# A change to a kernel

A Trainium2 kernel in Tile for eight cores. Each change is traced through the code before it is run; then its result is given, and at the end why.

## The inputs

From the reference program:

~~~python
kernel_name = 'mk_seq_postln_d1_jaxref_r8_39c0b5'
~~~

The reference program's inputs, by name, type and shape, before any split over the cores:

~~~text
L0_attn_x: bfloat16 [1, 2048, 128]
L0_attn_W_dq: bfloat16 [64, 128]
L0_attn_W_uq: bfloat16 [128, 64]
L0_attn_W_dkv: bfloat16 [64, 128]
L0_attn_W_uk: bfloat16 [128, 64]
L0_attn_W_uv: bfloat16 [128, 64]
L0_attn_W_o: bfloat16 [128, 128]
L0_ffn_w_router: bfloat16 [128, 8]
L0_ffn_wi: bfloat16 [8, 128, 512]
L0_ffn_wo: bfloat16 [8, 512, 128]
~~~

## The kernel

This version passes the check below.

~~~python
from concourse import mybir
import concourse.bass as bass
F32 = mybir.dt.float32
BF = mybir.dt.bfloat16
F16 = mybir.dt.float16
I32 = mybir.dt.int32
U32 = mybir.dt.uint32
ALU = mybir.AluOpType
AF = mybir.ActivationFunctionType
AX = mybir.AxisListType
ET = mybir.EngineType
RG = [list(range(8))]
SCALE = 8.0 ** -0.5
EPS = 1e-5
CAP = 80.0
HEAD = 155.0
TOP = 212.0
def input_shard_spec():
    return {"L0_attn_W_o": (("core_a", "core_b", "hbm"), None)}
def exchange(tc, o, i, **k):
    with tc.collective(replica_groups=RG, shared_outs=[o], sems=1) as cc:
        (r,) = cc.sems
        inc = cc.remote_dma_broadcast_einops(o, i, remote_sem=r, **k)
        cc.wait_inc(r, inc, acquire=[o])
def kernel(tc, ins, outs):
    nc = tc.nc
    with tc.sbuf_pool(name="const", bufs=1) as cp, tc.sbuf_pool(name="work", bufs=1) as wp, \
            tc.psum_pool(name="ps", bufs=1) as ps:
        with tc.manual_schedule(engines={ET.PE, ET.Activation, ET.DVE}):
            body(tc, nc, ins, outs[0], cp, wp, ps)
def body(tc, nc, ins, out, cp, wp, ps):
    x = ins["L0_attn_x"]
    V_, A_, T_, G_ = nc.vector, nc.scalar, nc.tensor, nc.gpsimd
    def sb(shape, dt, name):
        return cp.tile(shape, dt, name=name)
    def tmp(shape, dt, name, bufs=2):
        return wp.tile(shape, dt, name=name, tag=name, bufs=bufs)
    cnt = [0]
    def bank(i):
        return ps.tile([128, 512], F32, name=f"bank{i}", tag=f"bank{i}", bufs=1, offset=2048 * i)
    def pair():
        i = cnt[0] % 3
        cnt[0] += 1
        return i
    def stile():
        i = pair()
        return ps.tile([128, 2, 512], F32, name=f"pair{i}", tag=f"pair{i}", bufs=1, offset=4096 * i)
    def stwo():
        i = pair()
        return bank(2 * i), bank(2 * i + 1)
    def mtile():
        return bank(7)
    iop = sb([128, 1], I32, "iop")
    ioc = sb([128, 128], F32, "ioc")
    wuq = sb([128, 64], BF, "wuq")
    wuk = sb([128, 64], BF, "wuk")
    wuv = sb([128, 64], BF, "wuv")
    wdq = sb([64, 128], BF, "wdq")
    wdkv = sb([64, 128], BF, "wdkv")
    wo_s = sb([16, 128], BF, "wo_s")
    xt = sb([128, 2, 8, 128], BF, "xt")
    warm = sb([128, 128], BF, "warm")
    A_.preload_act_table_set("natural_log_exp_and_others")
    nc.sync.dma_start(out=wuq[:], in_=ins["L0_attn_W_uq"][:, :])
    nc.sync.dma_start(out=wuk[:], in_=ins["L0_attn_W_uk"][:, :])
    nc.sync.dma_start(out=wdq[:], in_=ins["L0_attn_W_dq"][:, :])
    nc.sync.dma_start(out=wdkv[:], in_=ins["L0_attn_W_dkv"][:, :])
    for hf in range(2):
        nc.sync.dma_start(out=xt[:, hf], in_=x[0, 1024 * hf:1024 * hf + 1024, :].rearrange("(p j) c -> p j c", j=8))
    V_.memset(warm[:], 0.5)
    G_.iota(iop[:], [[0, 1]], base=0, channel_multiplier=1)
    G_.iota(ioc[:], [[1, 128]], base=0, channel_multiplier=0, allow_small_or_imprecise_dtypes=True)
    G_.dma_start(out=wo_s[:], in_=ins["L0_attn_W_o"][:, :])
    G_.dma_start(out=wuv[:], in_=ins["L0_attn_W_uv"][:, :])
    pid_v = V_.partition_id()
    pid_g = G_.partition_id()
    pid_s = nc.sync.partition_id()
    iopf = sb([128, 1], F32, "iopf")
    V_.tensor_copy(iopf[:], iop[:])
    idf = sb([128, 128], F32, "idf")
    V_.tensor_scalar(idf[:], ioc[:], iopf[:, 0:1], None, ALU.is_equal)
    idb = sb([128, 128], BF, "idb")
    V_.tensor_copy(idb[:], idf[:])
    PH = sb([128, 4, 32], F16, "PH")
    PL = sb([128, 4, 32], F16, "PL")
    G_.memset(PH[:], 0.0)
    G_.memset(PL[:], 0.0)
    wdqs = sb([64, 16], F32, "wdqs")
    G_.tensor_copy(wdqs[:], wdq[:, bass.ds(pid_g * 16, 16)])
    wdkv32 = sb([64, 128], F32, "wdkv32")
    G_.tensor_copy(wdkv32[:], wdkv[:])
    CP = sb([128, 4, 4, 128], F16, "CP")
    G_.memset(CP[:, 1], 0.0)
    V = sb([128, 16, 2, 17], F32, "V")
    VB = sb([128, 16, 2, 17], BF, "VB")
    G_.memset(V[:, :, :, 8:16], 0.0)
    G_.memset(V[:, :, :, 16:17], 1.0)
    G_.memset(VB[:, :, :, 16:17], 1.0)
    qmi = sb([128, 1], I32, "qmi")
    V_.tensor_single_scalar(qmi[:], iop[:], 31, ALU.bitwise_and)
    qm = sb([128, 1], F32, "qm")
    V_.tensor_copy(qm[:], qmi[:])
    row0 = sb([128, 1], F32, "row0")
    t0 = sb([128, 1], F32, "t0")
    t1 = sb([128, 1], F32, "t1")
    mnk = sb([128, 1], F32, "mnk")
    mnq = sb([128, 1], F32, "mnq")
    idh = sb([128, 128], F16, "idh")
    hkm = sb([128, 2, 128], F16, "hkm")
    hm = sb([128, 2], F32, "hm")
    hbi = sb([128, 1], I32, "hbi")
    hb = sb([128, 1], F32, "hb")
    WSC = bank(6)
    def keep_warm(n, cols=512, dst=None):
        for _ in range(n):
            T_.matmul((WSC if dst is None else dst)[:, 0:cols], warm[:],
                      warm[:].unsqueeze(1).to_broadcast([128, cols // 128, 128]), start=True, stop=True)
    keep_warm(5)
    keep_warm(1, 128)
    m = mtile()
    T_.matmul(m[0:64, 0:128], wuq[:], idb[:], start=True, stop=True)
    T_.matmul(m[0:64, 128:192], wuq[:], wuk[:], start=True, stop=True)
    keep_warm(2)
    U = sb([64, 64], F32, "U")
    V_.tensor_copy(U[:], m[0:64, 128:192])
    uqs = sb([64, 16], BF, "uqs")
    V_.tensor_copy(uqs[:], m[0:64, bass.ds(pid_v * 16, 16)])
    V_.tensor_single_scalar(row0[:], qm[:], 0.0, ALU.is_equal)
    V_.tensor_single_scalar(t0[:], qm[:], 9.0, ALU.is_ge)
    V_.tensor_single_scalar(t1[:], qm[:], 17.0, ALU.is_ge)
    V_.tensor_single_scalar(hbi[:], iop[:], 5, ALU.logical_shift_right)
    V_.tensor_single_scalar(mnq[:], t1[:], -1.0, ALU.mult)
    V_.tensor_sub(mnk[:], t1[:], t0[:])
    V_.tensor_copy(hb[:], hbi[:])
    w = mtile()
    T_.matmul(w[0:64, 64:80], U[:], wdqs[:], start=True, stop=True)
    T_.matmul(w[:, 0:16], wdq[:], uqs[:], start=True, stop=True)
    keep_warm(1)
    kv = sb([64, 16], F32, "kv")
    V_.tensor_copy(kv[:], w[0:64, 64:80])
    V_.tensor_add(mnk[:], mnk[:], row0[:])
    for h in range(2):
        V_.tensor_single_scalar(hm[:, h:h + 1], hb[:], float(h), ALU.is_equal)
    V_.tensor_copy(idh[:], idf[:])
    T_.matmul(w[:, 16:32], wdkv32[:], kv[:], start=True, stop=True)
    w4 = w[:, 0:32].rearrange("p (g d) -> p g d", g=4).unsqueeze(2).to_broadcast([128, 4, 3, 8])
    PH4 = PH[:, :, 1:25].rearrange("p g (a d) -> p g a d", a=3)
    PL4 = PL[:, :, 1:25].rearrange("p g (a d) -> p g a d", a=3)
    V_.tensor_copy(PH4, w4)
    V_.tensor_tensor(PL4, w4, PH4, ALU.subtract)
    xT = sb([128, 2048], BF, "xT")
    def transpose_x(g, dst):
        hf, lo = g // 2, 64 * (g % 2)
        sv = dst.rearrange("c (p j) -> c j p", j=8)
        for j in range(8):
            T_.matmul(sv[:, j, :], xt[lo:lo + 64, hf, j, :], idb[lo:lo + 64, lo:lo + 64], start=True, stop=True)
    QA = sb([128, 2048], F16, "QA")
    KA = sb([128, 2048], F16, "KA")
    WT = {0: PH, 1: PL}
    def project(dst, qk, G):
        cols = slice(512 * G, 512 * G + 512)
        for n in range(2):
            for par in range(2):
                T_.matmul(dst[64 * par:64 * par + 64, :],
                          WT[n][:, 2 * qk:2 * qk + 2, :].rearrange("p h c -> p (h c)"), xT[:, cols],
                          start=n == 0, stop=n == 1)
    kxs = []
    def norm_a(blocks, nv):
        nb = len(blocks)
        for n_, blk in enumerate(blocks):
            T_.matmul(nv[:, 32 * n_:32 * n_ + 32], xT[:, 128 * blk:128 * blk + 128], PH[:, :, 1:9],
                      start=True, stop=True)
        sq = tmp([128, 8, 32], F32, "sq")
        return sq, nb
    def norm_b(sq, nb):
        n2 = tmp([128, 4, nb], F32, f"n2{nb}")
        V_.reduce_sum(n2[:].rearrange("p g b -> p b g"), sq[:, 0:nb].rearrange("p b (g d) -> p b g d", g=4), axis=AX.X)
        return n2
    def norm_c(n2, nb, nv):
        T_.matmul(nv[0:2 * nb, 256:384], n2[:, 2:4, :].rearrange("p h b -> p (h b)"), idf[:], start=True, stop=True)
        km = tmp([16, 1], F32, "km")
        V_.reduce_max(km[0:2 * nb], nv[0:2 * nb, 256:384], axis=AX.X)
        return km
    def norm_d(km, nb, nv):
        T_.matmul(nv[:, 384:384 + 2 * nb], km[0:2 * nb, 0:1].to_broadcast([2 * nb, 128]), idf[0:2 * nb, 0:2 * nb],
                  start=True, stop=True)
        kx = sb([128, 2], F32, f"kx{len(kxs)}")
        V_.reduce_max(kx[:], nv[:, 384:384 + 2 * nb].rearrange("p (h b) -> p h b", h=2), axis=AX.X)
        if kxs:
            V_.tensor_tensor(kx[:], kx[:], kxs[-1][:], ALU.max)
        kxs.append(kx)
    def norm_e(n2, nb):
        b9 = tmp([128, 8, 2], F32, "b9")
        V_.scalar_tensor_tensor(b9[:, 0:nb], n2[:, 0:2, :].rearrange("p h b -> p b h"), 9.05,
                                kxs[-1][:].unsqueeze(1).to_broadcast([128, nb, 2]), ALU.mult, ALU.mult)
        bi = tmp([128, 8, 2], I32, "bi")
        V_.tensor_single_scalar(bi[:, 0:nb], b9[:, 0:nb].bitcast(I32), 1, ALU.logical_shift_right)
        bs = tmp([128, 8, 2], I32, "bs")
        V_.tensor_single_scalar(bs[:, 0:nb], bi[:, 0:nb], 0x1FC00000, ALU.add)
        return bs
    def sample(G, hq, dst):
        for i in range(1 if G == 0 else 0, 4):
            T_.matmul(dst[:, 128 * i:128 * i + 128], hq[:, 128 * i:128 * i + 128], hkm[:, :, 0:64],
                      start=True, stop=True)
    def sample0(hq, dst):
        T_.matmul(dst[:, 0:256], hq[:, 0:128], hkm[:].rearrange("p h k -> p (h k)"), start=True, stop=True)
        for h in range(2):
            T_.matmul(dst[:, 128 * h:128 * h + 128], idb[:], negm[:], start=False, stop=True, skip_group_check=True)
    def ref_max(cm, dst, i0):
        V_.reduce_max(cm[:, i0:4].rearrange("p i h -> p (i h)"),
                      dst[:, 128 * i0:512].rearrange("p (i h k) -> p (i h) k", i=4 - i0, h=2), axis=AX.X)
    def ref_place(G, cm, bs, b0):
        i0 = 1 if G == 0 else 0
        cr = tmp([128, 4, 2], F32, "cr")
        V_.scalar_tensor_tensor(cr[:, i0:4], bs[:].bitcast(F32)[:, b0 + i0:b0 + 4, :], -3 * (TOP + HEAD), cm[:, i0:4],
                                ALU.add, ALU.max)
        if i0:
            V_.tensor_copy(cr[:, 0, :], cm[:, 0, :])
        V_.tensor_scalar(CP[:, G].rearrange("p i (a h z) -> p i a h z", a=2, h=2)[:, :, :, :, 0],
                         cr[:].unsqueeze(2).to_broadcast([128, 4, 2, 2]), -1.0 / 3, -HEAD, ALU.mult, ALU.add)
    def place_ref(G, dst):
        for i in range(4):
            T_.matmul(dst[:, 128 * i:128 * i + 128], CP[:, G, i, :], idh[:], start=False, stop=True,
                      skip_group_check=True)
    def low(dst, hi, mn, src):
        V_.scalar_tensor_tensor(dst, hi, mn[:, 0:1], src, ALU.mult, ALU.add)
    def hik(dst, src, act):
        if act:
            A_.activation(dst, src, AF.Identity, bias=row0[:, 0:1])
        else:
            V_.tensor_scalar(dst, src, row0[:, 0:1], None, ALU.add)
    def hiq(dst, src, act):
        if act:
            A_.activation(dst, src, AF.Copy)
        else:
            V_.tensor_copy(dst, src)
    def qc(G):
        return slice(512 * G, 512 * G + 512)
    WVh = sb([128, 16], F16, "WVh")
    WVl = sb([128, 16], F16, "WVl")
    woT = sb([128, 16], BF, "woT")
    kvv = sb([64, 16], F32, "kvv")
    def value_weights_a(m):
        T_.matmul(m[:, 0:16], wo_s[:], idb[0:16, 0:16], start=True, stop=True)
        A_.activation(woT[:], m[:, 0:16], AF.Copy)
    def value_weights_b(m):
        T_.matmul(m[0:64, 16:32], wuv[:], woT[:], start=True, stop=True)
        A_.activation(kvv[:], m[0:64, 16:32], AF.Copy)
    def value_weights_c(m):
        T_.matmul(m[:, 32:48], wdkv32[:], kvv[:], start=True, stop=True)
        A_.activation(WVh[:], m[:, 32:48], AF.Copy)
        V_.tensor_tensor(WVl[:], m[:, 32:48], WVh[:], ALU.subtract)
    negm = sb([128, 128], BF, "negm")
    negT = sb([128, 128], BF, "negT")
    hk0 = sb([128, 512], F16, "hk0")
    hk1 = sb([128, 512], F16, "hk1")
    hq0 = sb([128, 512], F16, "hq0")
    hq1 = sb([128, 512], F16, "hq1")
    bk0, bq1, bx0, bx1, bk1, bw = bank(0), bank(1), bank(2), bank(3), bank(4), bank(5)
    transpose_x(0, bx0[:])
    transpose_x(1, bx1[:])
    value_weights_a(bw)
    A_.activation(xT[:, 0:512], bx0[:], AF.Copy)
    V_.tensor_copy(xT[:, 512:1024], bx1[:])
    nv = WSC
    project(bk0[:], 1, 0)
    sq, nb = norm_a(range(8), nv)
    A_.activation(sq[:].rearrange("p b c -> p (b c)"), nv[:, 0:256], AF.Square)
    n2 = norm_b(sq, 8)
    project(bq1[:], 0, 1)
    for h in range(2):
        A_.activation(hkm[:, h, :], bk0[:, 0:128], AF.Copy, scale=hm[:, h:h + 1])
    hik(hk0[:], bk0[:], True)
    hiq(hq1[:], bq1[:], False)
    km = norm_c(n2, 8, nv)
    ms = mtile()
    sample(1, hq1, ms[:])
    norm_d(km, 8, nv)
    cm1 = tmp([128, 4, 2], F32, "cm")
    ref_max(cm1, ms, 0)
    bs = norm_e(n2, 8)
    ref_place(1, cm1, bs, 4)
    keep_warm(2, dst=bk1)
    value_weights_b(bw)
    keep_warm(2, dst=bk1)
    bx2, bx3 = bank(2), bank(3)
    transpose_x(2, bx2[:])
    transpose_x(3, bx3[:])
    A_.activation(xT[:, 1024:1536], bx2[:], AF.Copy)
    A_.activation(xT[:, 1536:2048], bx3[:], AF.Copy)
    keep_warm(2, dst=bk1)
    low(KA[:, qc(0)], hk0[:], mnk, bk0[:])
    place_ref(1, bq1[:])
    low(QA[:, qc(1)], hq1[:], mnq, bq1[:])
    value_weights_c(bw)
    project(bk1[:], 1, 1)
    hik(hk1[:], bk1[:], True)
    sel = sb([128, 18], F32, "sel")
    mT = sb([128, 128], F32, "mT")
    W15 = sb([128, 15, 128], BF, "W15")
    Wp = sb([128, 8, 128], BF, "Wp")
    onesb = sb([128, 128], BF, "onesb")
    epst = sb([128, 1], F32, "epst")
    wr = sb([128, 8], BF, "wr")
    wr32 = sb([128, 8], F32, "wr32")
    wrc = sb([128, 8], F32, "wrc")
    cen = sb([128, 128], F32, "cen")
    xo = sb([128, 2, 128], BF, "xo")
    wi = sb([128, 8, 512], BF, "wi")
    wo = sb([128, 8, 4, 128], BF, "wo")
    nc.sync.dma_start(out=xo[:], in_=x[0, :, :].rearrange("(T p r) c -> p T r c", T=2, r=8)[:, :, bass.ds(pid_s, 1), :])
    nc.sync.dma_start(out=wr[:], in_=ins["L0_ffn_w_router"][:, :])
    for hh in range(2):
        nc.sync.dma_start(out=wi[:, 4 * hh:4 * hh + 4, :],
                          in_=ins["L0_ffn_wi"][4 * hh:4 * hh + 4].rearrange("e h f -> h e f"))
        nc.sync.dma_start(out=wo[:, 4 * hh:4 * hh + 4, :, :],
                          in_=ins["L0_ffn_wo"][4 * hh:4 * hh + 4].rearrange("e (p f) h -> p e f h", f=4))
    G_.memset(CP[:, 0], 0.0)
    G_.tensor_scalar(mT[:], ioc[:], iopf[:, 0:1], None, ALU.is_ge)
    G_.memset(CP[:, 2:4], 0.0)
    G_.memset(epst[:], EPS)
    strict = sb([128, 128], BF, "strict")
    G_.tensor_scalar(strict[:], ioc[:], iopf[:, 0:1], None, ALU.is_gt)
    G_.tensor_copy(W15[:, 0:8, :], strict[:].unsqueeze(1).to_broadcast([128, 8, 128]))
    incl = sb([128, 128], BF, "incl")
    G_.tensor_copy(incl[:], mT[:])
    G_.tensor_copy(W15[:, 8:15, :], incl[:].unsqueeze(1).to_broadcast([128, 7, 128]))
    G_.tensor_copy(Wp[:].rearrange("p s q -> p (s q)"),
                   W15[:].rearrange("p s q -> p (s q)")[:, bass.ds(pid_g * 128, 1024)])
    G_.memset(onesb[:], 1.0)
    G_.tensor_copy(wr32[:], wr[:])
    G_.tensor_single_scalar(cen[:], idf[:], 1.0 / 128, ALU.subtract)
    tgt = sb([128, 1], F32, "tgt")
    def consts():
        V_.tensor_scalar(hbi[:], iop[:], 5, 1, ALU.logical_shift_right, ALU.bitwise_and)
        V_.tensor_copy(hb[:], hbi[:])
        V_.tensor_single_scalar(tgt[:], qm[:], 8.0, ALU.is_ge)
        V_.scalar_tensor_tensor(qm[:], tgt[:], -8.0, qm[:], ALU.mult, ALU.add)
        V_.scalar_tensor_tensor(tgt[:], hb[:], 9.0, qm[:], ALU.mult, ALU.add)
        V_.scalar_tensor_tensor(tgt[:], t1[:], -100.0, tgt[:], ALU.mult, ALU.add)
        V_.tensor_scalar(sel[:], ioc[:, 0:18], tgt[:, 0:1], None, ALU.is_equal)
    def router_const():
        m = mtile()
        T_.matmul(m[:, 0:8], cen[:], wr32[:], start=True, stop=True)
        V_.tensor_copy(wrc[:], m[:, 0:8])
    def values(b0, nb, m=None):
        m = mtile() if m is None else m
        for n_ in range(nb):
            blk = b0 + n_
            for n, W_ in enumerate((WVh, WVl)):
                T_.matmul(m[:, 16 * n_:16 * n_ + 16], xT[:, 128 * blk:128 * blk + 128], W_[:], start=n == 0, stop=n == 1)
        V_.tensor_copy(V[:, b0:b0 + nb, :, 0:8], m[:, 0:16 * nb].rearrange("p (b h d) -> p b h d", b=nb, h=2))
        G_.tensor_copy(VB[:, b0:b0 + nb, :, 0:8], V[:, b0:b0 + nb, :, 0:8])
        G_.tensor_tensor(VB[:, b0:b0 + nb, :, 8:16], V[:, b0:b0 + nb, :, 0:8], VB[:, b0:b0 + nb, :, 0:8], ALU.subtract)
    st = {}
    def late_q1(G):
        m = mtile()
        hq_ = tmp([128, 512], F16, "hql", 2)
        project(m[:], 0, G)
        hiq(hq_[:], m[:], False)
        st["hq%d" % G] = hq_
    def late_q2(G):
        m = mtile()
        project(m[:], 0, G)
        place_ref(G, m[:])
        low(QA[:, qc(G)], st["hq%d" % G][:], mnq, m[:])
    def late_k(G):
        m = mtile()
        hk_ = tmp([128, 512], F16, "hkl", 1)
        project(m[:], 1, G)
        hik(hk_[:], m[:], False)
        low(KA[:, qc(G)], hk_[:], mnk, m[:])
    def late_sample(G, bs_, b0):
        cm = tmp([128, 4, 2], F32, "cm")
        m = mtile()
        sample(G, st["hq%d" % G], m[:])
        ref_max(cm, m, 1 if G == 0 else 0)
        if G == 0:
            st["cm0"] = cm
        else:
            ref_place(G, cm, st["bs"] if bs_ is None else bs_, b0)
    def group0_sample0():
        m = mtile()
        sample0(st["hq0"], m)
        cm = st["cm0"]
        V_.reduce_max(cm[:, 0, :], m[:, 0:256].rearrange("p (h k) -> p h k", h=2), axis=AX.X)
        ref_place(0, cm, bs, 0)
    def key1():
        low(KA[:, qc(1)], hk1[:], mnk, bk1[:])
        V_.tensor_scalar(negm[:], ioc[:], iopf[:, 0:1], -1e30, ALU.is_gt, ALU.mult)
        V_.tensor_scalar(negT[:], ioc[:], iopf[:, 0:1], -1e30, ALU.is_lt, ALU.mult)
    def late_norm_a():
        m = WSC
        sq, nb = norm_a(range(8, 16), m[:])
        nqk = tmp([128, 256], F32, "nqk")
        V_.tensor_copy(nqk[:], m[:, 0:256])
        G_.tensor_tensor(sq[:].rearrange("p b c -> p (b c)"), nqk[:], nqk[:], ALU.mult)
        st["sq2"] = sq
    def late_norm_c():
        st["n2"] = norm_b(st["sq2"], 8)
        st["km"] = norm_c(st["n2"], 8, WSC)
    def late_norm_d():
        norm_d(st["km"], 8, WSC)
        st["bs"] = norm_e(st["n2"], 8)
        st["yt"] = bank(6)
        V_.memset(st["yt"][:], 0.0)
    def units(G):
        full = [[[(j, 0, 512, 0)], [(j + 1, 0, 512, 0)]] for j in range(0, 4 * G, 2)]
        return full + [[[(4 * G, 0, 512, 0)], [(4 * G + 1, 128, 384, 0)]],
                       [[(4 * G + 2, 256, 256, 0), (4 * G + 3, 384, 128, 256)]]]
    def scores(G, unit):
        ts = [stile() for _ in unit]
        for t, tile_ in zip(ts, unit):
            for (j, off, wdt, col) in tile_:
                for h in range(2):
                    r = 32 * (2 * (j % 2) * (len(tile_) == 1) + h)
                    T_.matmul(t[:, h, col:col + wdt], KA[r:r + 32, 128 * j:128 * j + 128],
                              QA[r:r + 32, 512 * G + off:512 * G + off + wdt], start=True, stop=True)
                if j == 0 and G == 0:
                    for h in range(2):
                        T_.matmul(t[:, h, 0:128], idb[:], negT[:], start=False, stop=True, skip_group_check=True)
        Ps = []
        for t, tile_ in zip(ts, unit):
            wtot = sum(c[2] for c in tile_)
            P = tmp([128, 2, 512], F32, "P", 9)
            A_.activation(P[:, :, 0:wtot], t[:, :, 0:wtot], AF.Exp, scale=SCALE)
            Ps.append(P)
        return Ps
    def mask(G, unit, Ps, last):
        for P, tile_ in zip(Ps, unit):
            for (j, off, wdt, col) in tile_:
                if j >= 4 * G and j > 0:
                    (V_ if last else G_).tensor_tensor(P[:, :, col:col + 128], P[:, :, col:col + 128],
                                                       mT[:].unsqueeze(1).to_broadcast([128, 2, 128]), ALU.mult)
    def halves(Ps):
        out_ = []
        for n_, P in enumerate(Ps):
            Lo = tmp([128, 2, 512], BF, "Lo", 6)
            (G_, V_)[n_].tensor_tensor(Lo[:], P[:], P[:].bitcast(BF)[:, :, 1::2], ALU.subtract)
            out_.append(Lo)
        return out_
    def pv(G, unit, Ps, Ls):
        yt = st["yt"]
        if Ls is None:
            for P, tile_ in zip(Ps, unit):
                for (j, off, wdt, col) in tile_:
                    for h in range(2):
                        r = 32 * (2 * (j % 2) + h)
                        T_.matmul(yt[r:r + 17, off:off + wdt], V[:, j, h, :], P[:, h, col:col + wdt],
                                  start=j < 2, stop=j >= 4 * G + 2)
            return
        for n_ in range(2):
            for P, Lo, tile_ in zip(Ps, Ls, unit):
                (j, off, wdt, col), = tile_
                for h in range(2):
                    r = 32 * (2 * (j % 2) + h)
                    src = Lo[:, h, :] if n_ else P[:].bitcast(BF)[:, h, 1::2]
                    T_.matmul(yt[r:r + 17, :], VB[:, j, h, :], src, start=j < 2 and n_ == 0, stop=False)
    Y = sb([128, 2, 8, 16], F32, "Y")
    def finish_a(G, last):
        ysb = tmp([128, 512], F32, "ysb")
        yt = st["yt"]
        if last:
            A_.activation(ysb[:], yt[:], AF.Copy)
        else:
            V_.tensor_copy(ysb[:], yt[:])
        if G == 1:
            V_.memset(yt[64:128, 0:128], 0.0)
        st["ysb"] = ysb
    def finish_b(G):
        b = G % 2
        ysb = st["ysb"]
        m = mtile()
        mv = m[:, 0:144].rearrange("p (s c) -> p s c", s=8)
        yv = ysb[:].rearrange("p (t s) -> p s t", s=8)
        for a in range(2):
            for S in range(8):
                p0 = 64 * b + 32 * a
                T_.matmul(mv[p0:p0 + 32, S, :], yv[:, S, 32 * a:32 * a + 32], sel[:], start=True, stop=True)
        rng = slice(64 * b, 64 * b + 64)
        mvh = mv[rng].rearrange("p s (h c) -> p s h c", h=2)
        rec = tmp([128, 8, 2], F32, "rec")
        V_.reciprocal(rec[rng], mvh[:, :, :, 8])
        yn = tmp([128, 8, 16], F32, "yn")
        V_.tensor_tensor(yn[rng].rearrange("p s (h d) -> p s h d", h=2), mvh[:, :, :, 0:8],
                         rec[rng].unsqueeze(3).to_broadcast([64, 8, 2, 8]), ALU.mult)
        exchange(tc, Y[rng, G // 2], yn[rng], rearrange="R p S c -> S p R c")
    def ln_stats(z, name):
        s6 = tmp([128, 6], F32, name + "s")
        V_.bn_stats(s6[:], z)
        mv = tmp([128, 2], F32, name + "m")
        V_.bn_aggr(mv[:], s6[:])
        lnv = tmp([128, 1], F32, name + "l")
        A_.activation(lnv[:], mv[:, 1:2], AF.Ln, bias=epst[:, 0:1])
        r = tmp([128, 1], F32, name + "r")
        A_.activation(r[:], lnv[:], AF.Exp, scale=-0.5)
        return mv, r
    def ln_apply(dst, z, mv, r):
        V_.tensor_scalar(dst, z, mv[:, 0:1], r[:, 0:1], ALU.subtract, ALU.mult)
    x1 = sb([128, 2, 128], F32, "x1")
    OUT = sb([128, 2, 128], BF, "OUT")
    ALLO = sb([128, 2, 8, 128], BF, "ALLO")
    mo = [dict(), dict()]
    def moe_z(T):
        z = tmp([128, 128], F32, "z")
        V_.tensor_add(z[:], Y[:, T].rearrange("p r c -> p (r c)"), xo[:, T, :])
        m = mtile()
        T_.matmul(m[:, 0:128], z[:], idf[:], start=True, stop=True)
        mo[T].update(z=z, zm=m)
    def moe_zT(T):
        zT = tmp([128, 128], F32, "zT")
        V_.tensor_copy(zT[:], mo[T]["zm"][:, 0:128])
        m = mtile()
        T_.matmul(m[:, 0:8], zT[:], wrc[:], start=True, stop=True)
        lg = tmp([128, 8], F32, "lg")
        V_.tensor_copy(lg[:], m[:, 0:8])
        mo[T]["lgs"] = lg
        mo[T]["lnm"], mo[T]["lnr"] = ln_stats(mo[T]["z"][:], "ln1")
    def moe_route(T):
        lg = mo[T]["lgs"]
        mx = tmp([128, 8], F32, "mx")
        ix = tmp([128, 8], U32, "ix")
        V_.max_with_indices(mx[:], ix[:], lg[:])
        ixf = tmp([128, 2], F32, "ixf")
        V_.tensor_copy(ixf[:], ix[:, 0:2])
        mk = tmp([128, 2, 8], BF, "mk")
        V_.tensor_tensor(mk[:], ioc[:, 0:8].unsqueeze(1).to_broadcast([128, 2, 8]),
                         ixf[:].unsqueeze(2).to_broadcast([128, 2, 8]), ALU.is_equal)
        MA = tmp([128, 8, 16], BF, "MA")
        exchange(tc, MA[:], mk[:].rearrange("p k e -> p (k e)"), repeat="R p c -> S p R c")
        ln_apply(x1[:, T, :], mo[T]["z"][:], mo[T]["lnm"], mo[T]["lnr"])
        m = mtile()
        T_.matmul(m[:, 0:128], x1[:, T, :], idf[:], start=True, stop=True)
        xTb = tmp([128, 128], BF, "xTb")
        if T == 1:
            A_.activation(xTb[:], m[:, 0:128], AF.Copy)
        else:
            V_.tensor_copy(xTb[:], m[:, 0:128])
        mo[T].update(MA=MA, mk=mk, mx=mx, xTb=xTb)
    def moe_gates(T):
        mx, mk, r = mo[T]["mx"], mo[T]["mk"], mo[T]["lnr"]
        nmx = tmp([128, 1], F32, "nmx")
        V_.tensor_scalar(nmx[:], mx[:, 0:1], r[:, 0:1], -1.0, ALU.mult, ALU.mult)
        ex = tmp([128, 8], F32, "ex")
        sm = tmp([128, 1], F32, "sm")
        A_.activation(ex[:], mx[:], AF.Exp, bias=nmx[:, 0:1], scale=r[:, 0:1], accum_out=sm[:])
        rs = tmp([128, 1], F32, "rs")
        V_.reciprocal(rs[:], sm[:])
        gt = tmp([128, 2], F32, "gt")
        V_.tensor_scalar(gt[:], ex[:, 0:2], rs[:, 0:1], None, ALU.mult)
        gm = tmp([128, 2, 8], F32, "gm")
        V_.tensor_tensor(gm[:], mk[:], gt[:].unsqueeze(2).to_broadcast([128, 2, 8]), ALU.mult)
        mo[T]["gm"] = gm
    def moe_pos(T):
        MA, gm = mo[T]["MA"], mo[T]["gm"]
        pos = mtile()
        for k in range(8):
            T_.matmul(pos[:, 0:16], Wp[:, k, :], MA[:, 7 - k, :], start=k == 0, stop=False)
        for k in range(8):
            T_.matmul(pos[:, 8:16], onesb[:], MA[:, k, 0:8], start=False, stop=k == 7)
        cb2 = tmp([128, 16], F32, "cb2")
        V_.scalar_tensor_tensor(cb2[:], pos[:, 0:16], CAP, gm[:].rearrange("p k e -> p (k e)"), ALU.is_lt, ALU.mult)
        cb = tmp([128, 8], F32, "cb")
        V_.tensor_add(cb[:], cb2[:, 0:8], cb2[:, 8:16])
        mo[T]["cb"] = cb
    def ffn_in(T, e, hp, act):
        for f in range(4):
            T_.matmul(hp[:, 128 * f:128 * f + 128], wi[:, e, f::4], mo[T]["xTb"][:], start=True, stop=True)
        hT = tmp([128, 512], BF, "hT", 6)
        if act:
            A_.activation(hT[:], hp, AF.Relu)
        else:
            V_.tensor_relu(hT[:], hp)
        mo[T]["h%d" % e] = hT
    def ffn_out(T, e, o):
        hT = mo[T]["h%d" % e]
        for f in range(4):
            T_.matmul(o, hT[:, 128 * f:128 * f + 128], wo[:, e, f, :], start=f == 0, stop=f == 3)
    def combine(T, e, o):
        if e == 0:
            mo[T]["acc"] = tmp([128, 128], F32, "acc")
        acc = mo[T]["acc"]
        V_.scalar_tensor_tensor(acc[:], o, mo[T]["cb"][:, e:e + 1], x1[:, T, :] if e == 0 else acc[:], ALU.mult, ALU.add)
    def moe_end(T):
        acc = mo[T]["acc"]
        mv, r = ln_stats(acc[:], "ln2")
        ln_apply(OUT[:, T, :], acc[:], mv, r)
        exchange(tc, ALLO[:, T], OUT[:, T, :], repeat="R p c -> S p R c")
        nc.sync.dma_start(out=out[0, 1024 * T:1024 * T + 1024, :].rearrange("(p r) c -> p (r c)", r=8),
                          in_=ALLO[:, T].rearrange("p r c -> p (r c)"))
    def ffn0_in(e):
        m = mtile()
        ffn_in(0, e, m[:], False)
    def ffn0_out(*es):
        m = mtile()
        for n_, e in enumerate(es):
            ffn_out(0, e, m[:, 128 * n_:128 * n_ + 128])
        for n_, e in enumerate(es):
            combine(0, e, m[:, 128 * n_:128 * n_ + 128])
    def L(f, *a):
        return lambda: f(*a)
    steps = [(G, u) for G in (1, 0, 2, 3) for u in units(G)]
    fills = {
        0: ([late_norm_a, key1, L(values, 0, 8)], [L(late_q1, 0)]),
        1: ([lambda: keep_warm(3, dst=mtile()), late_norm_c, L(late_sample, 0, bs, 0)], [late_norm_d, group0_sample0]),
        2: ([L(late_q2, 0)], [L(late_q1, 2)]),
        3: ([L(late_sample, 2, None, 0)], [L(late_k, 2)]),
        4: ([L(late_q2, 2)], [L(values, 8, 8), consts]),
        5: ([router_const], []),
        6: ([L(finish_b, 1)], [L(late_q1, 3)]),
        7: ([L(late_sample, 3, None, 4)], [L(late_k, 3)]),
        8: ([L(finish_b, 0)], [L(late_q2, 3)]),
        10: ([L(moe_z, 0)], [L(moe_zT, 0)]),
        11: ([L(moe_route, 0)], [L(moe_gates, 0)]),
        12: ([L(ffn0_in, 0)], [L(ffn0_in, 1)]),
        13: ([L(moe_pos, 0)], [L(ffn0_out, 0, 1)]),
        14: ([L(finish_b, 2)], [L(ffn0_in, 2)]),
        15: ([L(ffn0_in, 3)], [L(ffn0_out, 2, 3)]),
        16: ([L(ffn0_in, 4)], [L(ffn0_in, 5)]),
        17: ([L(ffn0_out, 4, 5)], [L(ffn0_in, 6)]),
        18: ([L(ffn0_in, 7)], [L(ffn0_out, 6, 7)]),
    }
    N = len(steps)
    split = {1, 7, 9, 13, 15, 17}
    Pq, Lq = {}, {}
    nxt = 0
    for k in range(N + 2):
        if k < N:
            Pq[k] = scores(*steps[k])
        if 0 < k <= N:
            p = k - 1
            mask(*steps[p], Pq[p], p >= N - 2)
            Lq[p] = halves(Pq[p]) if p in split else None
        for f in fills.get(k, ([], []))[0]:
            f()
        while nxt < N and nxt + (3 if nxt in split else 2) <= k:
            G, u = steps[nxt]
            pv(G, u, Pq.pop(nxt), Lq.pop(nxt))
            nxt += 1
            if nxt == N or steps[nxt][0] != G:
                finish_a(G, nxt == N)
        for f in fills.get(k, ([], []))[1]:
            f()
    finish_b(3)
    moe_end(0)
    keep_warm(6, dst=st["yt"])
    moe_z(1)
    moe_zT(1)
    moe_route(1)
    moe_gates(1)
    Oa, Ob = stwo()
    hp = [b_[:] for b_ in stwo() + stwo()]
    def o1(e):
        return (Oa if e < 4 else Ob)[:, 128 * (e % 4):128 * (e % 4) + 128]
    for e in range(4):
        ffn_in(1, e, hp[e], e % 2 == 0)
    ffn_out(1, 0, o1(0))
    ffn_out(1, 1, o1(1))
    ffn_in(1, 4, hp[0], True)
    ffn_in(1, 5, hp[1], False)
    ffn_out(1, 2, o1(2))
    ffn_out(1, 3, o1(3))
    ffn_in(1, 6, hp[2], True)
    ffn_in(1, 7, hp[3], False)
    moe_pos(1)
    for e in range(4, 8):
        ffn_out(1, e, o1(e))
    cb = mo[1]["cb"]
    tt = sb([128, 5, 128], F32, "tt")
    for e in range(3):
        A_.activation(tt[:, e, :], o1(e), AF.Copy, scale=cb[:, e:e + 1])
    V_.scalar_tensor_tensor(tt[:, 3, :], o1(3), cb[:, 3:4], x1[:, 1, :], ALU.mult, ALU.add)
    V_.tensor_scalar(tt[:, 4, :], o1(4), cb[:, 4:5], None, ALU.mult)
    V_.scalar_tensor_tensor(tt[:, 3, :], o1(5), cb[:, 5:6], tt[:, 3, :], ALU.mult, ALU.add)
    V_.scalar_tensor_tensor(tt[:, 4, :], o1(6), cb[:, 6:7], tt[:, 4, :], ALU.mult, ALU.add)
    V_.scalar_tensor_tensor(tt[:, 3, :], o1(7), cb[:, 7:8], tt[:, 3, :], ALU.mult, ALU.add)
    acc = tmp([128, 128], F32, "acc")
    V_.reduce_sum(acc[:], tt[:].rearrange("p e c -> p c e"), axis=AX.X)
    mo[1]["acc"] = acc
    moe_end(1)
~~~

## The check

Each version is built for the chip and then run in the instruction-level simulator with its race detector on. The run must end, and the outputs must be finite and agree with the reference within bounds. A version can fail by a data race, a semaphore race, a deadlock, NaN or inf, wrong values, a read of memory that it has not written, or a refusal by the build. The simulator fills memory that was never written with NaN and refuses most reads of bytes that still belong to an earlier tile. Tile gives a tile its slot at its first write; tiles of one tag take their slots in the order in which the code first writes them, while other ready work may be reordered; a deadlock over slots is found when the kernel is built. The race detector takes semaphore waits and drains, with what follows from them, as order. Queue order serves between TensorE's matmuls and transposes, except in the row-tile case below; on another engine it does not order a compute instruction's write after an earlier compute instruction's read, whatever the distance. It also counts as data races, when nothing orders them, two engines on one PSUM bank and 32-partition quadrant, reads included; two matmuls from different row tiles of one tiling mode into one bank and quadrant; and two Pool instructions in which different Q7 cores both read or both write the same 16 partitions, the cores being counted from each operand's start partition. A wait on an engine's compute instruction covers its earlier compute instructions. Most reads of SBUF or PSUM bytes last written under another tensor's name are refused, padding included.

## Change 1, to the kernel above

~~~diff
--- before.py
+++ after.py
@@ -256,45 +256,54 @@
     hk1 = sb([128, 512], F16, "hk1")
     hq0 = sb([128, 512], F16, "hq0")
     hq1 = sb([128, 512], F16, "hq1")
-    bk0, bq1, bx0, bx1, bk1, bw = bank(0), bank(1), bank(2), bank(3), bank(4), bank(5)
+    hk2 = sb([128, 512], F16, "hk2")
+    hq2 = sb([128, 512], F16, "hq2")
+    bk0, bq1, bx0, bx1, bx2, bx3 = bank(0), bank(1), bank(2), bank(3), bank(4), bank(5)
+    bw = mtile()
+    nv = WSC
     transpose_x(0, bx0[:])
     transpose_x(1, bx1[:])
     value_weights_a(bw)
     A_.activation(xT[:, 0:512], bx0[:], AF.Copy)
     V_.tensor_copy(xT[:, 512:1024], bx1[:])
-    nv = WSC
     project(bk0[:], 1, 0)
     sq, nb = norm_a(range(8), nv)
     A_.activation(sq[:].rearrange("p b c -> p (b c)"), nv[:, 0:256], AF.Square)
     n2 = norm_b(sq, 8)
     project(bq1[:], 0, 1)
+    transpose_x(2, bx2[:])
     for h in range(2):
         A_.activation(hkm[:, h, :], bk0[:, 0:128], AF.Copy, scale=hm[:, h:h + 1])
     hik(hk0[:], bk0[:], True)
     hiq(hq1[:], bq1[:], False)
+    transpose_x(3, bx3[:])
     km = norm_c(n2, 8, nv)
+    A_.activation(xT[:, 1024:1536], bx2[:], AF.Copy)
+    bk1 = bank(2)
+    project(bk1[:], 1, 1)
     ms = mtile()
     sample(1, hq1, ms[:])
     norm_d(km, 8, nv)
+    A_.activation(xT[:, 1536:2048], bx3[:], AF.Copy)
+    hik(hk1[:], bk1[:], True)
     cm1 = tmp([128, 4, 2], F32, "cm")
     ref_max(cm1, ms, 0)
     bs = norm_e(n2, 8)
     ref_place(1, cm1, bs, 4)
-    keep_warm(2, dst=bk1)
-    value_weights_b(bw)
-    keep_warm(2, dst=bk1)
-    bx2, bx3 = bank(2), bank(3)
-    transpose_x(2, bx2[:])
-    transpose_x(3, bx3[:])
-    A_.activation(xT[:, 1024:1536], bx2[:], AF.Copy)
-    A_.activation(xT[:, 1536:2048], bx3[:], AF.Copy)
-    keep_warm(2, dst=bk1)
+    b0_, bk2, b2_ = bank(3), bank(4), bank(5)
+    project(b0_[:], 0, 0)
+    hiq(hq0[:], b0_[:], True)
+    project(bk2[:], 1, 2)
+    hik(hk2[:], bk2[:], True)
     low(KA[:, qc(0)], hk0[:], mnk, bk0[:])
     place_ref(1, bq1[:])
     low(QA[:, qc(1)], hq1[:], mnq, bq1[:])
+    low(KA[:, qc(1)], hk1[:], mnk, bk1[:])
+    project(b2_[:], 0, 2)
+    hiq(hq2[:], b2_[:], True)
+    bw = mtile()
+    value_weights_b(bw)
     value_weights_c(bw)
-    project(bk1[:], 1, 1)
-    hik(hk1[:], bk1[:], True)
     sel = sb([128, 18], F32, "sel")
     mT = sb([128, 128], F32, "mT")
     W15 = sb([128, 15, 128], BF, "W15")
@@ -316,6 +325,8 @@
         nc.sync.dma_start(out=wo[:, 4 * hh:4 * hh + 4, :, :],
                           in_=ins["L0_ffn_wo"][4 * hh:4 * hh + 4].rearrange("e (p f) h -> p e f h", f=4))
     G_.memset(CP[:, 0], 0.0)
+    G_.tensor_scalar(negm[:], ioc[:], iopf[:, 0:1], -1e30, ALU.is_gt, ALU.mult)
+    G_.tensor_scalar(negT[:], ioc[:], iopf[:, 0:1], -1e30, ALU.is_lt, ALU.mult)
     G_.tensor_scalar(mT[:], ioc[:], iopf[:, 0:1], None, ALU.is_ge)
     G_.memset(CP[:, 2:4], 0.0)
     G_.memset(epst[:], EPS)
@@ -385,10 +396,8 @@
         cm = st["cm0"]
         V_.reduce_max(cm[:, 0, :], m[:, 0:256].rearrange("p (h k) -> p h k", h=2), axis=AX.X)
         ref_place(0, cm, bs, 0)
-    def key1():
-        low(KA[:, qc(1)], hk1[:], mnk, bk1[:])
-        V_.tensor_scalar(negm[:], ioc[:], iopf[:, 0:1], -1e30, ALU.is_gt, ALU.mult)
-        V_.tensor_scalar(negT[:], ioc[:], iopf[:, 0:1], -1e30, ALU.is_lt, ALU.mult)
+    def keys12():
+        low(KA[:, qc(2)], hk2[:], mnk, bk2[:])
     def late_norm_a():
         m = WSC
         sq, nb = norm_a(range(8, 16), m[:])
@@ -402,8 +411,7 @@
     def late_norm_d():
         norm_d(st["km"], 8, WSC)
         st["bs"] = norm_e(st["n2"], 8)
-        st["yt"] = bank(6)
-        V_.memset(st["yt"][:], 0.0)
+        st["yt"] = WSC
     def units(G):
         full = [[[(j, 0, 512, 0)], [(j + 1, 0, 512, 0)]] for j in range(0, 4 * G, 2)]
         return full + [[[(4 * G, 0, 512, 0)], [(4 * G + 1, 128, 384, 0)]],
@@ -512,15 +520,12 @@
         V_.tensor_copy(zT[:], mo[T]["zm"][:, 0:128])
         m = mtile()
         T_.matmul(m[:, 0:8], zT[:], wrc[:], start=True, stop=True)
-        lg = tmp([128, 8], F32, "lg")
-        V_.tensor_copy(lg[:], m[:, 0:8])
-        mo[T]["lgs"] = lg
-        mo[T]["lnm"], mo[T]["lnr"] = ln_stats(mo[T]["z"][:], "ln1")
+        mo[T]["lgs"] = m
     def moe_route(T):
         lg = mo[T]["lgs"]
         mx = tmp([128, 8], F32, "mx")
         ix = tmp([128, 8], U32, "ix")
-        V_.max_with_indices(mx[:], ix[:], lg[:])
+        V_.max_with_indices(mx[:], ix[:], lg[:, 0:8])
         ixf = tmp([128, 2], F32, "ixf")
         V_.tensor_copy(ixf[:], ix[:, 0:2])
         mk = tmp([128, 2, 8], BF, "mk")
@@ -528,6 +533,7 @@
                          ixf[:].unsqueeze(2).to_broadcast([128, 2, 8]), ALU.is_equal)
         MA = tmp([128, 8, 16], BF, "MA")
         exchange(tc, MA[:], mk[:].rearrange("p k e -> p (k e)"), repeat="R p c -> S p R c")
+        mo[T]["lnm"], mo[T]["lnr"] = ln_stats(mo[T]["z"][:], "ln1")
         ln_apply(x1[:, T, :], mo[T]["z"][:], mo[T]["lnm"], mo[T]["lnr"])
         m = mtile()
         T_.matmul(m[:, 0:128], x1[:, T, :], idf[:], start=True, stop=True)
@@ -600,16 +606,17 @@
     def L(f, *a):
         return lambda: f(*a)
     steps = [(G, u) for G in (1, 0, 2, 3) for u in units(G)]
+    st["hq0"], st["hq2"] = hq0, hq2
     fills = {
-        0: ([late_norm_a, key1, L(values, 0, 8)], [L(late_q1, 0)]),
-        1: ([lambda: keep_warm(3, dst=mtile()), late_norm_c, L(late_sample, 0, bs, 0)], [late_norm_d, group0_sample0]),
-        2: ([L(late_q2, 0)], [L(late_q1, 2)]),
-        3: ([L(late_sample, 2, None, 0)], [L(late_k, 2)]),
-        4: ([L(late_q2, 2)], [L(values, 8, 8), consts]),
-        5: ([router_const], []),
-        6: ([L(finish_b, 1)], [L(late_q1, 3)]),
-        7: ([L(late_sample, 3, None, 4)], [L(late_k, 3)]),
-        8: ([L(finish_b, 0)], [L(late_q2, 3)]),
+        0: ([late_norm_a, keys12, L(values, 0, 8)], [L(late_sample, 0, bs, 0)]),
+        1: ([late_norm_c, group0_sample0], [late_norm_d]),
+        2: ([L(late_q2, 0)], [L(late_sample, 2, None, 0)]),
+        3: ([L(late_q2, 2)], [L(values, 8, 8), consts]),
+        4: ([router_const], [L(late_q1, 3)]),
+        5: ([L(late_k, 3)], []),
+        6: ([L(finish_b, 1)], [L(late_sample, 3, None, 4)]),
+        7: ([L(late_q2, 3)], []),
+        8: ([L(finish_b, 0)], []),
         10: ([L(moe_z, 0)], [L(moe_zT, 0)]),
         11: ([L(moe_route, 0)], [L(moe_gates, 0)]),
         12: ([L(ffn0_in, 0)], [L(ffn0_in, 1)]),
@@ -643,9 +650,11 @@
             f()
     finish_b(3)
     moe_end(0)
-    keep_warm(6, dst=st["yt"])
+    keep_warm(5, dst=st["yt"])
     moe_z(1)
+    keep_warm(1, dst=st["yt"])
     moe_zT(1)
+    keep_warm(4, dst=st["yt"])
     moe_route(1)
     moe_gates(1)
     Oa, Ob = stwo()
@@ -658,22 +667,22 @@
     ffn_out(1, 1, o1(1))
     ffn_in(1, 4, hp[0], True)
     ffn_in(1, 5, hp[1], False)
+    moe_pos(1)
     ffn_out(1, 2, o1(2))
     ffn_out(1, 3, o1(3))
     ffn_in(1, 6, hp[2], True)
     ffn_in(1, 7, hp[3], False)
-    moe_pos(1)
     for e in range(4, 8):
         ffn_out(1, e, o1(e))
     cb = mo[1]["cb"]
     tt = sb([128, 5, 128], F32, "tt")
-    for e in range(3):
-        A_.activation(tt[:, e, :], o1(e), AF.Copy, scale=cb[:, e:e + 1])
-    V_.scalar_tensor_tensor(tt[:, 3, :], o1(3), cb[:, 3:4], x1[:, 1, :], ALU.mult, ALU.add)
-    V_.tensor_scalar(tt[:, 4, :], o1(4), cb[:, 4:5], None, ALU.mult)
-    V_.scalar_tensor_tensor(tt[:, 3, :], o1(5), cb[:, 5:6], tt[:, 3, :], ALU.mult, ALU.add)
-    V_.scalar_tensor_tensor(tt[:, 4, :], o1(6), cb[:, 6:7], tt[:, 4, :], ALU.mult, ALU.add)
-    V_.scalar_tensor_tensor(tt[:, 3, :], o1(7), cb[:, 7:8], tt[:, 3, :], ALU.mult, ALU.add)
+    t0_ = tmp([128, 128], F32, "t0_")
+    for e in range(4):
+        A_.activation(t0_[:] if e == 0 else tt[:, e - 1, :], o1(e), AF.Copy, scale=cb[:, e:e + 1])
+    V_.scalar_tensor_tensor(tt[:, 3, :], o1(4), cb[:, 4:5], x1[:, 1, :], ALU.mult, ALU.add)
+    V_.scalar_tensor_tensor(tt[:, 4, :], o1(5), cb[:, 5:6], t0_[:], ALU.mult, ALU.add)
+    V_.scalar_tensor_tensor(tt[:, 3, :], o1(6), cb[:, 6:7], tt[:, 3, :], ALU.mult, ALU.add)
+    V_.scalar_tensor_tensor(tt[:, 4, :], o1(7), cb[:, 7:8], tt[:, 4, :], ALU.mult, ALU.add)
     acc = tmp([128, 128], F32, "acc")
     V_.reduce_sum(acc[:], tt[:].rearrange("p e c -> p c e"), axis=AX.X)
     mo[1]["acc"] = acc
~~~

### Trace

1. Hunks, in order.
 - Prologue: adds `hk2`, `hq2` (SBUF). `bx2,bx3` move from banks 2,3 to 4,5, `bk1` from bank 4 to 2, and `bw` from bank 5 to bank 7, with a second `bw`. New `b0_`, `bk2`, `b2_` on banks 3, 4, 5. `low(KA[:, qc(1)]…)` moves up, and the `keep_warm` calls into `bk1` go.
 - Constants: `negm`, `negT` move from DVE to Pool.
 - `key1` becomes `keys12` (`KA` group 2).
 - `late_norm_d`: `st["yt"] = WSC`, and the memset of bank 6 goes.
 - MoE: the logits stay in PSUM (`lgs = m`), and `ln_stats` moves into `moe_route`.
 - `fills` is rearranged; `hq0`, `hq2` enter `st`.
 - Tail: the warm-up is split, `moe_pos(1)` comes earlier, and the final sum is regrouped with `t0_`.

2. Prologue slots, bank by bank, since each tag has one buffer and PE, ACT and DVE run in written order.
 - Bank 2: `bx0` is last read by the `xT[:, 0:512]` copy, before `project(bk1[:], 1, 1)`.
 - Bank 3: `bx1` is last read by the `xT[:, 512:1024]` copy, before `project(b0_[:], 0, 0)`.
 - Bank 4: `bx2` is read into `xT[:, 1024:1536]`, before `project(bk2[:], 1, 2)`.
 - Bank 5: `bx3` is read into `xT[:, 1536:2048]`, before `project(b2_[:], 0, 2)`.
 - Bank 7: `w` ends with `PL4`; the first `bw` ends with the `woT` copy; `ms` ends with `ref_max`; the second `bw` starts after that.
 No old tile has an access after its successor's first write, so no slot cycle forms here.

3. Does the second `bw` need bytes of the first? `value_weights_b` writes columns 16:32 from `woT` (SBUF) and reads those. `value_weights_c` writes 32:48 from `kvv` and reads those. Nothing reads 0:16 again.

4. Are all `xT` columns written before use? `project(bk1,1,1)` needs 512:1024 and `project(b0_,0,0)` needs 0:512, both copied at the top. `project(bk2,1,2)` and `project(b2_,0,2)` need 1024:1536, copied by ACT two statements before `ms`. Blocks 8–15 for `late_norm_a` exist by k=0.

5. PSUM collisions in the new blocks: the Trainium skill says two engines on one bank and quadrant collide even when both only read. `bk1` is read by ACT in `hik(hk1…)` and by DVE in `low(KA[:, qc(1)], hk1…)`. The second consumes `hk1`, so a wait stands between them. `bk2` has the same chain through `hk2`. `b0_` and `b2_` are read by ACT only. In `value_weights_c` the DVE subtract consumes `WVh`, which the ACT read produces.

6. Row tiles: `transpose_x(2)` uses rows 0–63 into bank 4, `transpose_x(3)` rows 64–127 into bank 5. The banks differ, and the later projections contract over all 128 rows after the ACT copies. `value_weights_a` (16 rows) enters bank 7 only after DVE has read `w`.

7. Loop entry. `pair()` counts only `stile`/`stwo`, so k=0 takes pairs 0 and 1 (banks 0–3). `bk0`, `bq1`, `bk1`, `b0_` are all read by then. Pair 2 (banks 4,5) is first written at k=1, while `keys12` reads `bk2` in the k=0 fills and `hq2` has been drained earlier. Did `key1` have to be where it was? Banks 2,3 go at k=0, and the moved `low` stands before the loop.

8. Steps: G=1 is 0–3, G=0 is 4–5, G=2 is 6–11, G=3 is 12–19.
 - k=0: `late_sample(0)` sets `cm0` from `hq0`; k=1: `group0_sample0` places group 0; k=2: `late_q2(0)` writes `QA` before step 4.
 - k=1: `late_norm_d` makes `st["bs"]`; k=2: `late_sample(2)`; k=3: `late_q2(2)`, before step 6. `KA` group 2 is from k=0.
 - k=4 `late_q1(3)`, k=5 `late_k(3)`, k=6 sample, k=7 `late_q2(3)`, before step 12.
 Tag `cm` (2 buffers): `cm1`, `cm0`, then G=2 reuses `cm1` after `ref_place(1)`. Tag `bs` (2): the first is last used at k=1 and a second slot serves the other. `consts` at k=3 precedes `finish_b(1)` at k=6.

9. `negm`, `negT`: Pool writes them from `ioc` and `iopf`, SBUF on all 128 partitions, in the same form as `strict`. `sample0` reads `negm` at k=1 and scores read `negT` at k=4; the writes precede in the code, so Tile adds the waits.

10. Bank 6 without its memset. `pv` writes rows `r:r+17` of each quadrant, but `finish_a` reads `yt[:]` whole. Are rows 17–31 unwritten, or another tensor's? `keep_warm(5)` wrote all 128 partitions and 512 columns under the very tile `WSC`; `norm_a/c/d` later wrote finite values there. In `finish_b` these rows meet `sel`, where `t1` is 1 for `qm` ≥ 17, giving `tgt` near −100 and no match, so they multiply zero. The sum is unaffected.

11. Does stale data enter an accumulation? G=1 starts with j=0,1 over four separate quadrants, 512 columns each, `start=j < 2`; the Trainium skill says such a matmul clears the bits of its bank and quadrants and overwrites. G=0 has j=1 at columns 128:512 only; columns 0:128 of partitions 64–127 are zeroed by the `finish_a` memset at G=1, which is retained. DVE's reads in `norm_d` precede `pv` at k=2, within one tile that Tile tracks.

12. Logits in PSUM: for T=0, `moe_zT` ends the k=10 fills and `moe_route` opens the k=11 fills, with no `mtile` between. For T=1 only `keep_warm(4, dst=st["yt"])` (bank 6) intervenes. The read is `lg[:, 0:8]`, eight written columns. The skill lets DVE read PSUM, and exempts the find-index pair from its one-PSUM-input limit. `lnm`, `lnr` are set before `ln_apply` and `moe_gates`.

13. Tail. `moe_pos(1)` needs `MA`, `gm`, bank 7, all earlier in order. `hT` (6 buffers): e6, e7 reuse the slots of e0, e1, whose `ffn_out` is earlier. Final sum: `tt` 0–2 hold experts 1–3; slot 3 has 4, 6 and `x1`; slot 4 has 5, 7 and expert 0 through `t0_`. Each term occurs once, and all five slices are written. ACT reads only `Oa` and DVE only `Ob`. SBUF growth is about 3 KiB against a large margin.

14. Nothing found leads to a failure. The riskiest new access is the whole-bank read of `yt` as `WSC`; the full-width `keep_warm(5)` under that same tile and the zero rows of `sel` close it. The forecast is that the version passes.

Verdict before the run: it passes the check (chance of passing: 88 in 100).

### Result

The version passed the check.

## Why change 1 passed

A near version deadlocked:

~~~text
concourse.bass_interp.DeadlockException: Deadlock detected!
Tile pair1_387 (needed by I-390, InstMatmult from kernel.py::425) is waiting for a slot of tag 'pair1' (without tag= or offset=, a tile's tag is its name) of pool 'ps' (bufs=1); live tiles on the bytes of that tag's free slots: bank2_290.
If tiles on the same bytes must be live at the same time, give one of them other bytes, for example with offset= or a larger ring window.
Core 0, ins I-391, InstMatmult from kernel.py::425 deadlocked waiting for instruction I-390, InstMatmult from kernel.py::425 to start in instruction I-391
[cut]
~~~

From that version to this one:

~~~diff
--- before.py
+++ after.py
@@ -299,4 +299,5 @@
     place_ref(1, bq1[:])
     low(QA[:, qc(1)], hq1[:], mnq, bq1[:])
+    low(KA[:, qc(1)], hk1[:], mnk, bk1[:])
     project(b2_[:], 0, 2)
     hiq(hq2[:], b2_[:], True)
@@ -397,5 +398,4 @@
         ref_place(0, cm, bs, 0)
     def keys12():
-        low(KA[:, qc(1)], hk1[:], mnk, bk1[:])
         low(KA[:, qc(2)], hk2[:], mnk, bk2[:])
     def late_norm_a():
~~~

The tightest place is bank 2. The first loop trip calls `scores` on one unit of two tiles, and `stile()` hands out pair 0 (banks 0, 1) and pair 1 (banks 2, 3). Change 1 moved `bk1` from bank 4 to bank 2, so its last read must have finished before that trip's pair 1 matmuls can start. The line `low(KA[:, qc(1)], hk1[:], mnk, bk1[:])` now stands in the prologue and does that.

In the near version the same line stood in `keys12`, a k=0 fill written after the scores. The message names both sides: `pair1_387` waits for its slot, and the live tile is `bank2_290`, by the printed code `bk1`. The likely cycle is this: the pair 1 matmul waits for that `low`. In written DVE order the `low` follows the `nqk` copy of `late_norm_a`, and that copy waits for norm matmuls queued on TensorE behind the scores.

In the earlier passing kernel `key1` stood in the k=0 fills safely, because `bk1` was bank 4, part of pair 2, first written at k=1. The same fact still protects `bk2`, also bank 4, read in `keys12`.

The deciding rule comes from the message and the code: a slot is free only when every tile on its bytes has had its last access, and these engines keep their written order.

On a chip. No chip run of this version is shown, and a pass in the simulator leaves that open.

The trace in hindsight. The forecast was right. Step 7 decided it: it placed k=0 on banks 0–3, pair 2 at k=1, and asked whether `key1` could have stayed. Step 14 instead ranked the whole-bank `yt` read as riskiest.

Step 4 is false in "two statements before `ms`": the copy is the third statement before it, with `bk1 = bank(2)` and `project(bk1[:], 1, 1)` between. Step 9 is false in "in the same form as `strict`": `strict` has one operation, `negm` and `negT` add `-1e30, ALU.mult`. Step 7 names the wrong tile in "`hq2` has been drained earlier": the PSUM tile `b2_` on bank 5 is drained into `hq2`, which is first read at k=2.

Step 13's "large margin" was not added up; the run settles that the space suffices in the build. The run also settles the dropped memset of step 10 in the simulator.

To carry over. When a PSUM tile moves to another bank under a written-order schedule, recompute which later tile takes that bank and check that the moved tile's last read is written before that tile's first write.
